# A change to a kernel

A Trainium2 kernel in raw Bass. Each change is traced through the code before it is run; then its result is given, and at the end why.

## The inputs

From the reference program:

~~~python
kernel_name = 'mk_xattn_ffn_d1_seqx_r4_f7fc60'
~~~

The reference program's inputs, by name, type and shape:

~~~text
x: float32 [4, 1024, 256]
ctx_768: float32 [4, 154, 192]
L0_xattn_Wq: float32 [256, 1024]
L0_xattn_Wk: float32 [192, 1024]
L0_xattn_Wv: float32 [192, 1024]
L0_xattn_Wo: float32 [1024, 256]
L0_xattn_bo: float32 [256]
L0_ffn_w_gate: float32 [704, 256]
L0_ffn_w_up: float32 [704, 256]
L0_ffn_w_down: float32 [256, 704]
~~~

## The kernel

This version passes the check below. Parts that the changes do not touch are left out, as marked.

~~~python
from contextlib import ExitStack
import concourse.bass as bass
from concourse import mybir
ALU = mybir.AluOpType
ACT = mybir.ActivationFunctionType
AX_X = mybir.AxisListType.X
F32 = mybir.dt.float32
F32R = mybir.dt.float32r
U32 = mybir.dt.uint32
P = 128
BLOCK = 16
EPS = 1e-5
EXPONENT = 0x7F800000
STEP = 1.5 * 2.0**22
TIES_DOWN = 1.0 - 2.0**-22
LEAST_SCALE = 1e-12
def xattn_ffn_kernel(nc: bass.Bass, x, ctx_768, Wq, Wk, Wv, Wo, bo, w_gate, w_up, w_down, out):
    NB, N, C = x.shape
    _, M, CC = ctx_768.shape
    INNER = Wq.shape[1]
    F = w_gate.shape[0]
    D = 64
    H = INNER // D
    SCALE = float(D) ** -0.5
    KT = C // P
    PAIRS = H // 2
    GROUPS = H // 4
    TILES = NB * N // P
    TPB = N // P
    PPB = TPB // 2
    SLOTS = PAIRS
    REM = 32
    MP = P + REM
    UM = 2 * M
    FT = -(-F // P)
    FP = FT * P
    Q = 4
    QF = F // Q
    QB = QF // BLOCK
    CTX_T = -(-NB * M // P)
    CH = CC // 2
# ... lines 42 to 46 left out
    with ExitStack() as stack:
        def sb(name, shape, dt=F32):
            return stack.enter_context(nc.sbuf_tensor(name, shape, dt))
        def sem(name):
            return stack.enter_context(nc.semaphore(name))
# ... lines 52 to 57 left out
        WGU = sb("WGU", [P, KT, 2, 2, F], F32R)
        WD = sb("WD", [P, FT, 2 * C], F32R)
        K_sb = [sb(f"K_{n}", [P, PAIRS, UM], F32R) for n in ("hi", "lo")]
        VT = sb("VT", [P, PAIRS, 2 * MP])
# ... lines 62 to 66 left out
        probs = sb("probs", [P, H, MP])
# ... lines 68 to 83 left out
        xqT = [sb(f"xqT_{n}", [P, KT, P], F32R) for n in ("hi", "lo")]
        eh = sb("eh", [P, FP])
        gu = sb("gu", [P, 2, QF])
        hn, hc = sb("hn", [P, FP]), sb("hc", [P, F])
        xc = hc[:, 0:C]
        hqT = [sb(f"hqT_{n}", [P, FT, P], F32R) for n in ("hi", "lo")]
        probs_rows = probs[:, :, :].rearrange("p h m -> p (h m)")
        Wq_raw = probs_rows[:, 0:KT * INNER].rearrange("p (k n) -> p k n", k=KT)
        VT_rows = VT[:, :, :].rearrange("p u n -> p (u n)")
        ctx_raw = VT_rows[:, 0:CTX_T * CC].rearrange("p (r c) -> p r c", r=CTX_T)
        RAW_IN = [0, 1, 2, 0, 1, 0, 3, 4]
        raw = [eh[:, :], y_xn[:, :], x1_both[:, :, :].rearrange("p i n -> p (i n)"), VT_rows[:, 0:FP], VT_rows[:, FP:2 * FP]]
        raw_c, raw_s = [hc, hn], [hsc[:, :], gu[:, 0, 0:F // BLOCK]]
        T, S, R = TILES - 1, TILES - 2, TILES - 3
        ehT, hnT, hcT = (probs_rows[:, i * FP:(i + 1) * FP] for i in range(3))
        hscT, hriT = (probs_rows[:, 3 * FP + i * F // BLOCK:3 * FP + (i + 1) * F // BLOCK] for i in range(2))
        hqTT = [q_sb[i][:, 0:3, :].rearrange("p u n -> p (u n)").rearrange("p (j n) -> p j n", n=P) for i in range(2)]
        H_PARTS = [(0, 2 * P), (2 * P, 4 * P), (4 * P, F)]
        H_QUARTER = [1, 2, 3]
        def bank(name):
            return stack.enter_context(nc.psum_tensor(name, [P, 512], F32))
        ps_t, ps_q, ps_o, ps_m = (bank(n) for n in ("ps_t", "ps_q", "ps_o", "ps_m"))
        ps_s = [bank("ps_s0"), bank("ps_s1")]
        ps_g = [bank("ps_g0"), bank("ps_g1")]
        ps_gT = ps_s + ps_g
        ps_hT = [ps_q, ps_s[0], ps_g[0]]
        ps_hq = [ps_t, ps_o]
        BANKS = {"q": ps_q, "0": ps_g[0], "1": ps_g[1], "t": ps_t, "o": ps_o}
        FIRST_K = "0"
        def ctx_bank(r):
            return (ps_s[0], ps_s[1], ps_g[0], ps_g[0], ps_m)[r][:, (r == 3) * 2 * P:(r == 3) * 2 * P + 2 * P]
        ld_ctx, ld_rest, ld_w, ld_wo, ld_bo = (sem(n) for n in ("ld_ctx", "ld_rest", "ld_w", "ld_wo", "ld_bo"))
        ld_wk, ld_wv = sem("ld_wk"), sem("ld_wv")
        ld_wq = [sem(f"ld_wq{i}") for i in range(4)]
# ... lines 118 to 121 left out
        pad_p, ident_p, pow_p, kpad_p = (sem(n) for n in ("pad_p", "ident_p", "pow_p", "kpad_p"))
        pre_mm, pre_ev, wq_hi, wq_lo, ppad_v = (sem(n) for n in ("pre_mm", "pre_ev", "wq_hi", "wq_lo", "ppad_v"))
        raw_v, raw_p, raw_mm, raw_hi, raw_lo = (sem(n) for n in ("raw_v", "raw_p", "raw_mm", "raw_hi", "raw_lo"))
        k_mm, k_hi, k_lo, v_mm, v_ev = (sem(n) for n in ("k_mm", "k_hi", "k_lo", "v_mm", "v_ev"))
        b_mm, b_hi, b_lo = sem("b_mm"), sem("b_hi"), sem("b_lo")
        ln1_v, ln1_p, xln1_a = sem("ln1_v"), sem("ln1_p"), sem("xln1_a")
        xT_mm, xT_hi, xT_lo = sem("xT_mm"), sem("xT_hi"), sem("xT_lo")
        q_mm, q_hi, q_lo = sem("q_mm"), sem("q_hi"), sem("q_lo")
        s_mm, max_v, exp_a, rsum_v, norm_p = (sem(n) for n in ("s_mm", "max_v", "exp_a", "rsum_v", "norm_p"))
        t_mm, pT_hi, pT_lo, o_mm = sem("t_mm"), sem("pT_hi"), sem("pT_lo"), sem("o_mm")
        xr_p, x1_v, ln2_v, ln2_p, xln2_a = (sem(n) for n in ("xr_p", "x1_v", "ln2_v", "ln2_p", "xln2_a"))
        xq_v, xq_p, xqT_mm, xqT_hi, xqT_lo = (sem(n) for n in ("xq_v", "xq_p", "xqT_mm", "xqT_hi", "xqT_lo"))
        gu_mm, th_a, silu_v, h_v = (sem(n) for n in ("gu_mm", "th_a", "silu_v", "h_v"))
        hq_v, hq_p, hqT_mm, hqT_hi, hqT_lo = (sem(n) for n in ("hq_v", "hq_p", "hqT_mm", "hqT_hi", "hqT_lo"))
        d_mm, y_a, y_v = sem("d_mm"), sem("y_a"), sem("y_v")
        am_v, hs_v, hr_v, hr_p, hd_v = (sem(n) for n in ("am_v", "hs_v", "hr_v", "hr_p", "hd_v"))
        hT_mm, hT_hi, hT_lo = sem("hT_mm"), sem("hT_hi"), sem("hT_lo")
        block = stack.enter_context(nc.Block())
        def some(count):
            return not isinstance(count, int) or count > 0
        def schedule(eng, step, finish, first=None):
            if first:
                first(0, ("start", 0))
            else:
                step(0, 0, before=False, gate=False, down=False, out_=False, setup=("start", 0))
            step(0, 1, gate=False, down=False, out_=False, setup=("settle", 0))
            step(1, 0, down=False, out_=False)
            step(1, 1, out_=False)
            step(2, 0)
            step(2, 1)
            for b in range(1, NB):
                step(b * PPB - 1, 0, setup=("v", b))
                step(b * PPB - 1, 1, setup=("k", b))
                step(b * PPB, 0, setup=("roll", b))
                step(b * PPB, 1, setup=("settle", b))
                for j in range(1, PPB - 1):
                    step(b * PPB + j, 0)
                    step(b * PPB + j, 1)
            end = TILES // 2
            step(end - 1, 0, ahead=False)
            step(end - 1, 1, ahead=False, queries=False)
            finish()
        Q_SLOTS = [{0: 4, 1: 5, 2: 6, 4: 7}, {0: 0, 1: 1, 3: 2, 6: 3}]
        def q_slots(t, par):
            return {k: k + 2 for k in range(PAIRS - 2)} if isinstance(t, int) and t == 0 else Q_SLOTS[par]
        def q_unit(t, par, k):
            return q_slots(t, par).get(k)
        JOBS = {
# ... lines 170 to 179 left out
        B_ORDER = [("A", 0), ("C", 0), ("D", 0), ("A", 1), ("C", 1), ("A", 2), ("C", 2), ("D", 1), ("A", 3), ("C", 3)]
        B_AT = {job: n for n, job in enumerate(B_ORDER)}
        B_JOBS = len(B_ORDER)
        B_NEED = [1, 3, 4, 5, 6, 8, 9, 10]
        KV = PAIRS // 2
        def xT_bank(setup):
            return ps_m if setup else ps_q
        def jobs_at(setup, k):
            return JOBS[setup[0]].get(k, []) if setup else []
        def jobs_before(setup, k):
            if not setup or k > 0:
                return jobs_at(setup, k - 1)
            kind, b = setup
            if kind == "roll":
                return JOBS["k"][SLOTS - 1]
            if kind == "settle":
                return JOBS["roll"][SLOTS - 1] if b > 0 else []
            return []
        def job_done(kind, i, b):
            if kind == "V":
                return v_ev, KV * b + i + 1
            if kind == "K":
                return k_lo, KV * b + i + 1
            return b_lo, B_JOBS * b + B_AT[kind, i] + 1
        DOWN = FT
        CHUNKS = FT + C // P
        RAW_N = [2 * C] * FT + [F] * (C // P)
        RAW_AT = [0, 1, 3, 5, 6, 8, 11, 14]
        TURN_AT = [3, 4, 5, 7, 9, 12, 14, 15, 18, 19]
        RAW_T = [0]
        for c in range(CHUNKS):
            RAW_T.append(RAW_T[-1] + (1 if c < DOWN else 2))
        RAW_LD = [16 * (2 if c < DOWN else 1) for c in range(CHUNKS)]
        def raw_loaded(c):
            return ld_raw[RAW_IN[c]], sum(RAW_LD[i] for i in range(c + 1) if RAW_IN[i] == RAW_IN[c])
        def chunk_of(n):
            return max(c for c in range(CHUNKS) if RAW_T[c] <= n)
        def turn_at(t, k, later):
            return TURN_AT.index(SLOTS * t + k - later) if isinstance(t, int) and SLOTS * t + k - later in TURN_AT else None
        def raw_at(t, k, later):
            return RAW_AT.index(SLOTS * t + k - later) if isinstance(t, int) and SLOTS * t + k - later in RAW_AT else None
        def blocks(u):
            return 3 if u % 2 else 2
        def b_at(u, j):
            return 5 * (u // 2) + 2 * (u % 2) + j
        def parts(ps, n):
            return ps[:, 0:n * P].rearrange("p (k n) -> p k n", n=P)
        def xT_all(part):
            return xT[part][:, :, :].rearrange("p k (i n) -> p (k i) n", n=P)
        def raw_dst(c, r, part):
            if c >= DOWN:
                o = part * C + (c - DOWN) * P
                return WD[:, 3 * r:3 * r + 3, o:o + P], parts(ps_m, 3)
            n = c * P
            rows = min(P, F - n)
            dst = WGU[:, :, part, :, n:n + rows].rearrange("p k g n -> p g k n")
            return dst, ps_m[:, :].rearrange("p (g k n) -> p g k n", g=2, k=KT)[:, :, :, 0:rows]
        def k_dst(part, i, s):
            return K_sb[part][D * s:D * s + D, 2 * i:2 * i + 2, s * M:(s + 1) * M]
        def pair_of(ps, n):
            return ps[:, 0:2 * n].rearrange("p (i n) -> p i n", i=2)
        def b_blocks(kind, i):
            if kind == "D":
                return [10 * i + 4, 10 * i + 9]
            return [5 * i + (2 if kind == "C" else 0) + n for n in range(2)]
        def b_dst(part, kind, i):
            first, second = b_blocks(kind, i)
            return B_sb[:, first:second + 1:second - first, part * C:(part + 1) * C]
        @block.sync
        def _(sp):
            def load_xa(par, rows):
                sp.dma_start(xa[par][:, :], x_rows[rows, :]).then_inc(ld_xa[par], 16)
            def load_xr(par, rows):
                sp.dma_start(xr[par][:, :], x_rows[rows, :]).then_inc(ld_xr[par], 16)
            def load_raw(c):
                into = raw[RAW_IN[c]]
                if c >= DOWN:
                    n = (c - DOWN) * P
                    sp.dma_start(into[:, 0:F], w_down[n:n + P, :]).then_inc(ld_raw[RAW_IN[c]], 16)
                else:
                    n = c * P
                    rows = min(P, F - n)
                    for i, w in enumerate((w_gate, w_up)):
                        sp.dma_start(into[0:rows, i * C:(i + 1) * C], w[n:n + rows, :])\
                          .then_inc(ld_raw[RAW_IN[c]], 16)
            def load_w(w):
                sp.dma_start(W_sb[:, :, :], w.rearrange("(k p) n -> p k n", p=CH)).then_inc(ld_w, 16)
            def load_w_cols(w, cols, done):
                sp.dma_start(W_sb[:, :, cols], w[:, cols].rearrange("(k p) n -> p k n", p=CH)).then_inc(done, 16)
# ... lines 269 to 305 left out
            def store(pair, par):
                t = 2 * pair + par
                sp.wait_ge(y_v, t + 1)
                sp.dma_start(out_rows[bass.ts(t, P), :], y[par]).then_inc(st_y[par], 16)
            def residual(pair, par):
                t = 2 * pair + par
                sp.wait_ge(x1_v, t - 1)
                load_xr(par, bass.ts(t, P))
            def ahead_io(pair):
                sp.wait_ge(xT_mm, pair + 2)
                for par in range(2):
                    load_xa(par, bass.ts(2 * pair + 4 + par, P))
            def pair_io(pair):
                residual(pair, 0)
                store(pair - 2, 0)
                residual(pair, 1)
                ahead_io(pair)
                store(pair - 2, 1)
# ... lines 324 to 372 left out
        def _(pool):
# ... lines 374 to 379 left out
            pool.memset(hn[:, F:FP], 0.0).then_inc(pad_p, 1)
            def fp4(v, c, scale, done, before, ready, stages=range(3)):
                b = v.rearrange("p (b k) -> p b k", k=BLOCK)
                for i in stages:
                    if i == 0:
                        pool.wait_ge(*ready)
                        pool.tensor_tensor(v, v, c, ALU.add).then_inc(done, 1)
                    else:
                        pool.wait_ge(done, before + i)
                    if i == 1:
                        pool.tensor_tensor(v, v, c, ALU.subtract).then_inc(done, 1)
                    if i == 2:
                        pool.tensor_tensor(b, b, scale.unsqueeze(2).to_broadcast(list(b.shape)), ALU.mult)\
                            .then_inc(done, 1)
            def rstd(mv, rs, nm, ready, done, before):
                pool.wait_ge(*ready)
                pool.tensor_tensor(rs, rs, mv[:, 1:2], ALU.add).then_inc(done, 1)
                pool.tensor_tensor(nm, mv[:, 0:1], minus, ALU.mult).then_inc(done, 1)
                pool.wait_ge(done, before + 2)
                pool.tensor_tensor(rs, rs, pow_arg, ALU.pow).then_inc(done, 1)
                pool.wait_ge(done, before + 3)
                pool.tensor_tensor(nm, nm, rs, ALU.mult).then_inc(done, 1)
            pool.wait_ge(pow_p, 2)
            for n in range(2):
# ... lines 404 to 407 left out
            def round_chunk(c, stages):
                n = RAW_N[c]
                fp4(raw[RAW_IN[c]][:, 0:n], raw_c[c % 2][:, 0:n], raw_s[c % 2][:, 0:n // BLOCK], raw_p, 3 * c,
                    (raw_v, 6 * c + 6), stages)
            def normalise(t, u):
                pool.wait_ge(rsum_v, PAIRS * t + u + 1)
                unit = probs[:, 2 * u:2 * u + 2, 0:M]
                pool.tensor_tensor(unit, unit, rsum[:, 2 * u:2 * u + 2].unsqueeze(2)
                                   .to_broadcast([P, 2, M]), ALU.mult).then_inc(norm_p, 1)
            def quantise_hidden(n, stages):
                fp4(hn[:, 0:F], hc[:, :], hsc[:, :], hq_p, 3 * n, (hq_v, 9 * n + 9), stages)
            def add_bias(t):
                pool.wait_ge(ld_xr[t % 2], 16 * (t // 2 + 1))
                if t == 0:
                    pool.wait_ge(ld_bo, 16)
                pool.tensor_tensor(xr[t % 2][:, :], xr[t % 2][:, :], bo_all[:, :], ALU.add).then_inc(xr_p, 1)
# ... lines 424 to 436 left out
            def scale_x(e):
                pool.wait_ge(xq_v, 6 * e + 4)
                xb = xn.rearrange("p (b k) -> p b k", k=BLOCK)
                pool.tensor_tensor(xb, xb, xri[:, :].unsqueeze(2).to_broadcast(list(xb.shape)), ALU.mult).then_inc(xq_p, 1)
            def step(pair, par, own=True, before=True, gate=True, down=True, out_=True, ahead=True, queries=True,
                     setup=None):
# ... lines 443 to 455 left out
                    if isinstance(t, int) and t == 1 and k == 0:
                        pool.wait_ge(b_mm, B_JOBS)
                        for c in range(DOWN, CHUNKS):
                            pool.memset(raw[RAW_IN[c]][:, F:FP], 0.0).then_inc(pad_p, 1)
                    if isinstance(t, int) and t == 4 and k == 5:
                        pool.wait_ge(raw_mm, RAW_T[CHUNKS])
                        pool.memset(VT[:, :, :], 0.0).then_inc(pad_p, 1)
                    if own and ahead and k == 3:
                        rstd(mv1, rs1, nm1, (ln1_v, 3 * t + 12), ln1_p, 4 * t + 12)
                    if before and k == 4:
                        rstd(mv2, rs2, nm2, (ln2_v, 3 * e + 3), ln2_p, 4 * e)
                    if before and k == 6:
                        scale_x(e)
                    if before and k == 7:
                        fp4(xn, xc, xsc[:, :], xq_p, 4 * e + 1, (xq_v, 6 * e + 6))
            def finish():
                normalise(T, PAIRS - 1)
                quantise_hidden(R, (0, 1))
                rstd(mv2, rs2, nm2, (ln2_v, 3 * T + 3), ln2_p, 4 * T)
                quantise_hidden(R, (2,))
                quantise_hidden(S, range(3))
                for i, (a, b) in enumerate(H_PARTS[:2]):
                    fp4(hnT[:, a:b], hcT[:, a:b], hscT[:, a // BLOCK:b // BLOCK], hr_p, 3 * i, (hr_v, 3 * i + 3))
            schedule(pool, step, finish, first)
        @block.scalar
        def _(act):
            def hi_part(dst, src, ready, done):
                act.wait_ge(*ready)
                act.activation(dst, src, ACT.Copy).then_inc(done, 1)
            def q_hi_part(pair, u):
                hi_part(q_sb[0][:, u, :], ps_q[:, 0:2 * P], (q_mm, PAIRS * pair + u + 1), q_hi)
            def take_hi(job, b):
                kind, i, bank_ = job
                if kind == "V":
                    act.wait_ge(v_mm, KV * b + i + 1)
                    if i == 0:
                        act.wait_ge(pad_p, 2 if b == 0 else 5)
                    for s in range(2):
                        h = slice(D * s, D * s + D)
                        ins = act.activation(VT[h, 2 * i:2 * i + 2, s * MP:s * MP + M],
                                             pair_of(BANKS[bank_], M)[h], ACT.Copy)
# ... lines 497 to 507 left out
            def layer_norm1_out(n, par):
                act.wait_ge(ln1_p, 4 * n + 4)
                act.activation(xa[par][:, :], xa[par][:, :], ACT.Identity, bias=nm1[:, :], scale=rs1[:, :])\
                   .then_inc(xln1_a, 1)
            def context(r):
                rows = min(P, NB * M - r * P)
                cols = slice(r * P, r * P + rows)
                act.activation(ctxT[:, :, cols], ctx_bank(r)[0:CH, :].rearrange("p (k n) -> p k n", k=2)[:, :, 0:rows],
                               ACT.Copy).then_inc(pre_ev, 1)
            def wq_hi_part(i):
                n = slice(i * 2 * P, (i + 1) * 2 * P)
                act.wait_ge(ld_wq[i], 16)
                act.activation(Wq_sb[0][:, :, n], Wq_raw[:, :, n], ACT.Copy, scale=SCALE).then_inc(wq_hi, 1)
            for i in range(4):
                cols = slice(i * 2 * P, (i + 1) * 2 * P)
# ... lines 523 to 536 left out
            def chunk_hi(n):
                c = chunk_of(n)
                hi_part(*raw_dst(c, n - RAW_T[c], 0), (raw_mm, n + 1), raw_hi)
            def weights_hi(t, u):
                if some(PAIRS * t + u - 1):
                    act.wait_ge(o_mm, PAIRS * t + u - 1)
                hi_part(pT[u % 2][0][:, 0:blocks(u), :], parts(ps_t, blocks(u)), (t_mm, PAIRS * t + u + 1), pT_hi)
            def exponentials(t, k):
                act.wait_ge(max_v, PAIRS * t + k + 1)
                for s in range(2):
                    h = 2 * k + s
                    ins = act.activation(probs[:, h, 0:M], ps_s[k % 2][:, s * M:(s + 1) * M], ACT.Exp,
                                         bias=negmax[:, h:h + 1], accum_out=sums[:, h:h + 1])
                ins.then_inc(exp_a, 1)
            def layer_norm2_out(e):
                act.wait_ge(ln2_p, 4 * e + 4)
                if some(e):
                    act.wait_ge(xqT_mm, e)
                act.activation(xn, x1[e % 2], ACT.Identity, bias=nm2[:, :], scale=rs2[:, :]).then_inc(xln2_a, 1)
            def first(t, setup):
                for k in range(SLOTS):
# ... lines 558 to 576 left out
            def step(pair, par, own=True, before=True, gate=True, down=True, out_=True, ahead=True, queries=True,
# ... lines 578 to 580 left out
                for k in range(SLOTS):
# ... lines 582 to 596 left out
                    if gate and 3 <= k < Q + 3:
# ... lines 598 to 603 left out
                        act.wait_ge(gu_mm, Q * f + q + 1)
                        act.activation(eh[:, quarter], ps_g[q % 2][:, 0:QF], ACT.Tanh, scale=0.5).then_inc(th_a, 1)
                    if before and k == 5:
                        layer_norm2_out(e)
# ... lines 608 to 613 left out
                    if down and k == 2:
                        at = pair - 2 + par
                        act.wait_ge(x1_v, d + 1)
                        if some(at):
                            act.wait_ge(st_y[1 - par], 16 * at)
                        act.activation(y[1 - par], x1[1 - par], ACT.Copy).then_inc(y_a, 1)
            def tanh_gate(n, q, eh_, bank_):
                quarter = slice(q * QF, (q + 1) * QF)
                act.wait_ge(gu_mm, Q * n + q + 1)
                act.activation(eh_[:, quarter], bank_[:, 0:QF], ACT.Tanh, scale=0.5).then_inc(th_a, 1)
            def finish():
                for u in range(PAIRS - 3, PAIRS):
                    weights_hi(T, u)
                hi_part(xqT[0][:, :, :], parts(ps_m, KT), (xqT_mm, S + 1), xqT_hi)
                act.wait_ge(x1_v, R + 1)
                act.wait_ge(st_y[R % 2], 16 * (R // 2))
                act.activation(y[R % 2], x1[R % 2], ACT.Copy).then_inc(y_a, 1)
                act.wait_ge(hq_v, 9 * R + 7)
                for q in range(2):
                    tanh_gate(S, q, eh, ps_g[q % 2])
                act.wait_ge(ln2_p, 4 * T + 4)
                act.wait_ge(xqT_mm, T)
                act.activation(xn, x1[T % 2], ACT.Identity, bias=nm2[:, :], scale=rs2[:, :]).then_inc(xln2_a, 1)
                for q in range(2, Q):
                    tanh_gate(S, q, eh, ps_g[q % 2])
                for r in range(2):
                    hi_part(hqT[0][:, 3 * r:3 * r + 3, :], parts(ps_hq[r], 3), (hqT_mm, 2 * R + r + 1), hqT_hi)
                hi_part(xqT[0][:, :, :], parts(ps_q, KT), (xqT_mm, T + 1), xqT_hi)
                for q in range(Q):
                    tanh_gate(T, q, ehT, ps_gT[q])
                for r in range(2):
                    hi_part(hqT[0][:, 3 * r:3 * r + 3, :], parts(ps_hq[r], 3), (hqT_mm, 2 * S + r + 1), hqT_hi)
                for i in range(3):
                    hi_part(hqTT[0][:, 2 * i:2 * i + 2, :], parts(ps_hT[i], 2), (hT_mm, i + 1), hT_hi)
            schedule(act, step, finish, first)
        @block.vector
        def _(dve):
            def lo_part(dst, src, hi, ready, done):
                dve.wait_ge(*ready)
                dve.tensor_tensor(dst, src, hi.bitcast(F32), ALU.subtract).then_inc(done, 1)
            def q_lo_part(pair, u):
                lo_part(q_sb[1][:, u, :], ps_q[:, 0:2 * P], q_sb[0][:, u, :], (q_hi, PAIRS * pair + u + 1), q_lo)
            def take_lo(job, b):
                kind, i, bank_ = job
                if kind == "K":
                    dve.wait_ge(k_hi, KV * b + i + 1)
                    for s in range(2):
                        h = slice(D * s, D * s + D)
                        ins = dve.tensor_tensor(k_dst(1, i, s), pair_of(BANKS[bank_], M)[h],
                                                k_dst(0, i, s).bitcast(F32), ALU.subtract)
                    ins.then_inc(k_lo, 1)
                if kind in ("A", "C", "D"):
                    lo_part(b_dst(1, kind, i), pair_of(BANKS[bank_], C), b_dst(0, kind, i),
                            (b_hi, job_done(kind, i, b)[1]), b_lo)
            def stats(src, st, mv, rs, ready, v, before):
                dve.wait_ge(*ready)
                dve.bn_stats(st, src).then_inc(v, 1)
                dve.wait_ge(v, before + 1)
                dve.memset(rs, EPS).then_inc(v, 1)
                dve.bn_aggr(mv, st).then_inc(v, 1)
            def largest(src, am, v):
                dve.tensor_reduce(am, src.rearrange("p (b k) -> p b k", k=BLOCK), AX_X, ALU.max,
                                  apply_absolute_value=True).then_inc(v, 1)
            def fp4_scales(am, sc, ri, v, before):
                dve.wait_ge(v, before + 1)
                dve.tensor_scalar(sc, am, 1.0 / 6.0, LEAST_SCALE, ALU.mult, ALU.max).then_inc(v, 1)
                dve.wait_ge(v, before + 2)
                dve.reciprocal(ri, sc).then_inc(v, 1)
            def scaled(dst, src, ri, v, before):
                b = src.rearrange("p (b k) -> p b k", k=BLOCK)
                dve.wait_ge(v, before + 3)
                dve.scalar_tensor_tensor(dst.rearrange("p (b k) -> p b k", k=BLOCK), b, TIES_DOWN,
                                         ri.unsqueeze(2).to_broadcast(list(b.shape)), ALU.mult, ALU.mult)\
                    .then_inc(v, 1)
            def power(n_, c, ready, v):
                dve.wait_ge(*ready)
                dve.tensor_scalar(c.bitcast(U32), n_.bitcast(U32), EXPONENT, None, ALU.bitwise_and).then_inc(v, 1)
            def rounder(c, v, before):
                dve.wait_ge(v, before + 5)
                dve.tensor_scalar(c, c, STEP, STEP, ALU.mult, ALU.max).then_inc(v, 1)
            def layer_norm1(n, par, pairs):
                if some(n):
                    dve.wait_ge(xln1_a, n)
                stats(xa[par][:, :], st1, mv1, rs1, (ld_xa[par], 16 * pairs), ln1_v, 3 * n)
            def wq_lo_part(i):
                n = slice(i * 2 * P, (i + 1) * 2 * P)
                dve.wait_ge(wq_hi, i + 1)
                dve.scalar_tensor_tensor(Wq_sb[1][:, :, n], Wq_raw[:, :, n], SCALE, Wq_sb[0][:, :, n].bitcast(F32),
                                         ALU.mult, ALU.subtract).then_inc(wq_lo, 1)
            def chunk_scales(c):
                dve.wait_ge(*raw_loaded(c))
                nb = RAW_N[c] // BLOCK
                if c >= 2:
                    dve.wait_ge(raw_p, 3 * (c - 1))
                largest(raw[RAW_IN[c]][:, 0:RAW_N[c]], hri[:, 0:nb], raw_v)
                fp4_scales(hri[:, 0:nb], raw_s[c % 2][:, 0:nb], hri[:, 0:nb], raw_v, 6 * c)
            def chunk_divide(c):
                n = RAW_N[c]
                v = raw[RAW_IN[c]][:, 0:n]
                scaled(v, v, hri[:, 0:n // BLOCK], raw_v, 6 * c)
            def chunk_rounder(c):
                n = RAW_N[c]
                v = raw[RAW_IN[c]][:, 0:n]
                power(v, raw_c[c % 2][:, 0:n], (raw_v, 6 * c + 4), raw_v)
                rounder(raw_c[c % 2][:, 0:n], raw_v, 6 * c)
            def chunk_lo(n):
                c = chunk_of(n)
                (hi, src), (lo, _) = raw_dst(c, n - RAW_T[c], 0), raw_dst(c, n - RAW_T[c], 1)
                lo_part(lo, src, hi, (raw_hi, n + 1), raw_lo)
# ... lines 723 to 734 left out
            def weights_lo(t, u):
                n = blocks(u)
                lo_part(pT[u % 2][1][:, 0:n, :], parts(ps_t, n), pT[u % 2][0][:, 0:n, :],
                        (pT_hi, PAIRS * t + u + 1), pT_lo)
            def invert_sums(t, u):
                dve.wait_ge(exp_a, PAIRS * t + u + 1)
                dve.reciprocal(rsum[:, 2 * u:2 * u + 2], sums[:, 2 * u:2 * u + 2]).then_inc(rsum_v, 1)
            def silu(n, q):
                quarter = slice(q * QF, (q + 1) * QF)
                dve.wait_ge(th_a, Q * n + q + 1)
                dve.scalar_tensor_tensor(gu[:, q % 2, :], eh[:, quarter], 1.0, ps_g[q % 2][:, 0:QF],
                                         ALU.add, ALU.mult).then_inc(silu_v, 1)
            def hidden(n, q):
                quarter = slice(q * QF, (q + 1) * QF)
                dve.wait_ge(silu_v, Q * n + q + 1)
                dve.scalar_tensor_tensor(eh[:, quarter], ps_g[q % 2][:, QF:2 * QF], 0.5, gu[:, q % 2, :],
                                         ALU.mult, ALU.mult).then_inc(h_v, 1)
            def largest_score(t, k):
                dve.wait_ge(s_mm, PAIRS * t + k + 1)
                dve.tensor_reduce(negmax[:, 2 * k:2 * k + 2],
                                  ps_s[k % 2][:, 0:UM].rearrange("p (h m) -> p h m", h=2),
                                  AX_X, ALU.max, negate=True).then_inc(max_v, 1)
            def x_scales(e):
                dve.wait_ge(xln2_a, e + 1)
                if some(e):
                    dve.wait_ge(xq_p, 4 * e)
                largest(xn, xri[:, :], xq_v)
                fp4_scales(xri[:, :], xsc[:, :], xri[:, :], xq_v, 6 * e)
                dve.wait_ge(xq_v, 6 * e + 3)
                dve.tensor_scalar(xri[:, :], xri[:, :], TIES_DOWN, None, ALU.mult).then_inc(xq_v, 1)
            def first(t, setup):
                for k in range(SLOTS):
# ... lines 767 to 788 left out
            def step(pair, par, own=True, before=True, gate=True, down=True, out_=True, ahead=True, queries=True,
# ... lines 790 to 792 left out
                for k in range(SLOTS):
# ... lines 794 to 855 left out
                    if gate and 4 <= k < Q + 4:
                        q = k - 4
                        dve.wait_ge(h_v, Q * f + q + 1)
                        largest(eh[:, q * QF:(q + 1) * QF], hri[:, q * QB:(q + 1) * QB], hq_v)
                    if before and k == 6:
                        if down:
                            dve.wait_ge(hq_p, 3 * d + 2)
                        if isinstance(t, int) and t == 1:
                            dve.wait_ge(raw_p, 3 * 6 + 2)
                        power(xn, xc, (xq_p, 4 * e + 1), xq_v)
                        rounder(xc, xq_v, 6 * e)
                    if gate and k == 7:
                        if some(f):
                            dve.wait_ge(hq_p, 3 * f)
                        fp4_scales(hri[:, :], hsc[:, :], hri[:, :], hq_v, 9 * f + 3)
            def gate_by_up(n, q, eh_, bank_):
                quarter = slice(q * QF, (q + 1) * QF)
                dve.wait_ge(th_a, Q * n + q + 1)
                dve.scalar_tensor_tensor(gu[:, q % 2, :], eh_[:, quarter], 1.0, bank_[:, 0:QF],
                                         ALU.add, ALU.mult).then_inc(silu_v, 1)
                dve.wait_ge(silu_v, Q * n + q + 1)
                dve.scalar_tensor_tensor(eh_[:, quarter], bank_[:, QF:2 * QF], 0.5, gu[:, q % 2, :],
                                         ALU.mult, ALU.mult).then_inc(h_v, 1)
            def largest_of(n, q, eh_, ri, v):
                dve.wait_ge(h_v, Q * n + q + 1)
                largest(eh_[:, q * QF:(q + 1) * QF], ri[:, q * QB:(q + 1) * QB], v)
            def round_fp4(v, c, scale, ready, done, before):
                b = v.rearrange("p (b k) -> p b k", k=BLOCK)
                dve.wait_ge(*ready)
                dve.tensor_tensor(v, v, c, ALU.add).then_inc(done, 1)
                dve.wait_ge(done, before + 1)
                dve.tensor_tensor(v, v, c, ALU.subtract).then_inc(done, 1)
                dve.wait_ge(done, before + 2)
                dve.tensor_tensor(b, b, scale.unsqueeze(2).to_broadcast(list(b.shape)), ALU.mult).then_inc(done, 1)
            def hidden_lo(n, r):
                lo_part(hqT[1][:, 3 * r:3 * r + 3, :], parts(ps_hq[r], 3), hqT[0][:, 3 * r:3 * r + 3, :],
                        (hqT_hi, 2 * n + r + 1), hqT_lo)
            def hidden_part(i):
                a, b = H_PARTS[i]
                ba, bb = a // BLOCK, b // BLOCK
                dve.wait_ge(am_v, H_QUARTER[i] + 1)
                dve.tensor_scalar(hscT[:, ba:bb], hriT[:, ba:bb], 1.0 / 6.0, LEAST_SCALE, ALU.mult, ALU.max)\
                   .then_inc(hs_v, 1)
                dve.wait_ge(hs_v, 2 * i + 1)
                dve.reciprocal(hriT[:, ba:bb], hscT[:, ba:bb]).then_inc(hs_v, 1)
                dve.wait_ge(hs_v, 2 * i + 2)
                scaled(hnT[:, a:b], ehT[:, a:b], hriT[:, ba:bb], hr_v, 3 * (i - 1))
                power(hnT[:, a:b], hcT[:, a:b], (hr_v, 3 * i + 1), hr_v)
                rounder(hcT[:, a:b], hr_v, 3 * (i - 1))
                if i == 2:
                    round_fp4(hnT[:, a:b], hcT[:, a:b], hscT[:, ba:bb], (hr_v, 3 * i + 3), hd_v, 0)
            def hidden_part_lo(i):
                lo_part(hqTT[1][:, 2 * i:2 * i + 2, :], parts(ps_hT[i], 2), hqTT[0][:, 2 * i:2 * i + 2, :],
                        (hT_hi, i + 1), hT_lo)
            def add_y(n, bank_):
                dve.wait_ge(d_mm, n + 1)
                dve.tensor_tensor(x1[n % 2], x1[n % 2], bank_[:, 0:C], ALU.add).then_inc(y_v, 1)
            def finish():
                invert_sums(T, PAIRS - 1)
# ... lines 915 to 930 left out
                dve.tensor_tensor(x1[T % 2], xr[T % 2][:, :], ps_o[:, 0:C], ALU.add).then_inc(x1_v, 1)
                dve.wait_ge(xln2_a, T)
                stats(x1[T % 2], st2, mv2, rs2, (x1_v, T + 1), ln2_v, 3 * T)
                for q in range(2):
                    gate_by_up(S, q, eh, ps_g[q % 2])
                largest_of(S, 0, eh, hri, hq_v)
                dve.wait_ge(xln2_a, T + 1)
                dve.wait_ge(xq_p, 4 * T)
                largest(xn, xri[:, :], xq_v)
                fp4_scales(xri[:, :], xsc[:, :], xri[:, :], xq_v, 6 * T)
                scaled(xn, xn, xri[:, :], xq_v, 6 * T)
                dve.wait_ge(hq_p, 3 * R + 2)
                power(xn, xc, (xq_v, 6 * T + 4), xq_v)
                rounder(xc, xq_v, 6 * T)
                round_fp4(xn, xc, xsc[:, :], (xq_v, 6 * T + 6), xq_v, 6 * T + 6)
                gate_by_up(S, 2, eh, ps_g[0])
                lo_part(xqT[1][:, :, :], parts(ps_q, KT), xqT[0][:, :, :], (xqT_hi, T + 1), xqT_lo)
                gate_by_up(S, 3, eh, ps_g[1])
                for q in range(1, Q):
                    largest_of(S, q, eh, hri, hq_v)
                dve.wait_ge(hq_p, 3 * S)
                fp4_scales(hri[:, :], hsc[:, :], hri[:, :], hq_v, 9 * S + 3)
                hidden_lo(R, 0)
                dve.wait_ge(hqT_mm, 2 * S)
                scaled(hn[:, 0:F], eh[:, 0:F], hri[:, :], hq_v, 9 * S + 3)
                power(hn[:, 0:F], hc[:, :], (hq_v, 9 * S + 7), hq_v)
                rounder(hc[:, :], hq_v, 9 * S + 3)
                hidden_lo(R, 1)
                for q in range(2):
                    gate_by_up(T, q, ehT, ps_gT[q])
                    largest_of(T, q, ehT, hriT, am_v)
                hidden_part(0)
                gate_by_up(T, 2, ehT, ps_gT[2])
                largest_of(T, 2, ehT, hriT, am_v)
                hidden_part(1)
                dve.wait_ge(d_mm, R + 1)
                dve.wait_ge(y_a, R + 1)
                dve.tensor_tensor(y[R % 2], y[R % 2], ps_m[:, 0:C], ALU.add).then_inc(y_v, 1)
                for r in range(2):
                    hidden_lo(S, r)
                gate_by_up(T, 3, ehT, ps_gT[3])
                largest_of(T, 3, ehT, hriT, am_v)
                hidden_part_lo(0)
                hidden_part(2)
                for i in range(1, 3):
                    hidden_part_lo(i)
                add_y(S, ps_m)
                add_y(T, ps_s[1])
            schedule(dve, step, finish, first)
        @block.tensor
        def _(pe):
            m_before = [None]
            def m_free(otherwise, mine):
                wait = (m_before[0] if isinstance(mine[1], int) else None) or otherwise
                if wait:
                    pe.wait_ge(*wait)
                m_before[0] = mine if isinstance(mine[1], int) else None
            def transposes(src, n, done, into=ps_m):
                for j in range(n):
                    ins = pe.transpose(into[:, j * P:(j + 1) * P], src[:, j * P:(j + 1) * P], ident[:, :])
                if done is not None:
                    ins.then_inc(done, 1)
            def both_transposes(ps):
                for k in range(KT):
                    for i in range(2):
                        ins = pe.transpose(ps[:, (2 * k + i) * P:(2 * k + i + 1) * P],
                                           xa[i][:, k * P:(k + 1) * P], ident[:, :])
                ins.then_inc(xT_mm, 1)
            held = {}
            def free(name):
                if name in held:
                    pe.wait_ge(*held.pop(name))
            def project(ps, w, i, b, done):
                for n in range(2):
                    u = 2 * i + n
                    for half in range(2):
                        ins = pe.matmul(ps[:, n * M:(n + 1) * M], w[:, half, u * P:(u + 1) * P], ctxT[:, half, bass.ts(b, M)],
                                        start=(half == 0), stop=(half == 1))
                ins.then_inc(done, 1)
            def b_block(ps, block):
                u, at = block // 5 * 2, block % 5 * P
                pieces = [(u, at, 0, P)] if at < 2 * P else [(u + 1, at - 2 * MP, 0, P)]
                if block % 5 == 2:
                    pieces = [(u, at, 0, D), (u + 1, 0, D, D)]
                for u, at, row, rows in pieces:
                    ins = pe.matmul(ps[row:row + rows, :], VT[:, u, at:at + rows], Wo_sb[:, u, :],
                                    start=True, stop=True)
                return ins
# ... lines 1019 to 1059 left out
            def context_transposes(tiles):
                for r in tiles:
                    rows = min(P, NB * M - r * P)
                    for k in range(2):
                        ins = pe.transpose(ctx_bank(r)[0:CH, k * P:k * P + rows], ctx_raw[0:rows, r, k * CH:(k + 1) * CH],
                                           ident[0:rows, 0:rows])
                    ins.then_inc(pre_mm, 1)
            def warm(n):
                for _ in range(n):
                    pe.matmul(ps_q[:, 0:P], ident[:, :], ident[:, :], start=True, stop=True)
# ... lines 1070 to 1080 left out
            def chunk_transposes(n):
                c = chunk_of(n)
                pe.wait_ge(raw_p, 3 * c + 3)
                if c == DOWN:
                    pe.wait_ge(pad_p, 4)
                m_free(None, (raw_lo, n + 1))
                transposes(raw[RAW_IN[c]][:, 3 * (n - RAW_T[c]) * P:], 4 if c < DOWN else 3, raw_mm)
            def scores(t, pair, par, u, setup):
                pe.wait_ge(q_lo, PAIRS * pair + u + 1)
                if setup and setup[0] in ("start", "roll"):
                    pe.wait_ge(k_lo, KV * setup[1] + u // 2 + 1)
                if some(PAIRS * t + u - 1):
                    pe.wait_ge(exp_a, PAIRS * t + u - 1)
                terms = ((1, 0), (0, 1), (0, 0))
                for i, (a, b) in enumerate(terms):
                    ins = pe.matmul(ps_s[u % 2][:, 0:UM], q_sb[a][:, u, par * P:(par + 1) * P], K_sb[b][:, u, :],
                                    start=(i == 0), stop=(i == len(terms) - 1))
                ins.then_inc(s_mm, 1)
            def turn_probs(t, u):
                pe.wait_ge(norm_p, PAIRS * t + u + 1)
                if some(PAIRS * t + u):
                    pe.wait_ge(pT_lo, PAIRS * t + u)
                else:
                    free("t")
                for j in range(blocks(u)):
                    at = b_at(u, j) * P
                    ins = pe.transpose(ps_t[:, j * P:(j + 1) * P], probs_rows[:, at:at + P], ident[:, :])
                ins.then_inc(t_mm, 1)
# ... lines 1109 to 1124 left out
            def gate_up(f, q):
                free(str(q % 2))
                if q == 0:
                    pe.wait_ge(xqT_lo, f + 1)
                if some(Q * f + q - 1):
                    pe.wait_ge(h_v, Q * f + q - 1)
                if isinstance(f, int) and f == 0:
                    pe.wait_ge(raw_lo, RAW_T[-(-(q + 1) * QF // P)])
                gate_terms(ps_g[q % 2], q)
            def gate_terms(ps, q):
                hi, lo = xqT
                terms = [(x_, a, k) for k in range(KT) for x_, a in ((hi, 0), (hi, 1), (lo, 0))]
                for i, (x_, a, k) in enumerate(terms):
                    ins = pe.matmul(ps[:, 0:2 * QF], x_[:, k, :], WGU[:, k, a, :, q * QF:(q + 1) * QF],
                                    start=(i == 0), stop=(i == len(terms) - 1))
                ins.then_inc(gu_mm, 1)
            def down_product(d, otherwise):
                m_free(otherwise, (y_v, d + 1))
                pe.wait_ge(hqT_lo, 2 * d + 2)
                if isinstance(d, int) and d == 0:
                    pe.wait_ge(raw_lo, RAW_T[CHUNKS])
                down_terms(ps_m, *hqT, range(FT)).then_inc(d_mm, 1)
            def down_terms(ps, hi, lo, blocks_):
                for j in blocks_:
                    w = WD[:, j, :]
                    pe.matmul(ps[:, 0:C], lo[:, j, :], w[:, 0:C], start=(j == 0), stop=False)
                    pe.matmul(ps[:, 0:C], hi[:, j, :], w[:, C:2 * C], start=False, stop=False)
                    ins = pe.matmul(ps[:, 0:C], hi[:, j, :], w[:, 0:C], start=False, stop=(j == FT - 1))
                return ins
            def busy(ps, n):
                for _ in range(n):
                    pe.matmul(ps[:, 0:C], Wq_sb[0][:, 0, 0:P], Wq_sb[0][:, 0, 0:C], start=True, stop=True)
            def step(pair, par, own=True, before=True, gate=True, down=True, out_=True, ahead=True, queries=True,
# ... lines 1158 to 1161 left out
                for k in range(SLOTS):
# ... lines 1163 to 1176 left out
                    if down and k in (4, 5):
                        r = k - 4
                        if r == 0:
                            pe.wait_ge(hq_p, 3 * d + 3)
                        m_free((xqT_lo, e) if r == 0 else (hqT_lo, 2 * d + 1), (hqT_lo, 2 * d + r + 1))
                        transposes(hn[:, 3 * r * P:3 * (r + 1) * P], 3, hqT_mm)
# ... lines 1183 to 1195 left out
                    if kind == "v" and k < 2:
                        pe.wait_ge(h_v, Q * f)
                    if kind == "k" and k == 7 or kind == "roll" and k >= 6:
                        pe.wait_ge(h_v, Q * f + (Q if k == 7 else Q - 1))
                    if kind in ("v", "k", "start", "roll"):
                        made = [u + 1 for at, u in q_slots(t, par).items() if at <= k]
# ... lines 1202 to 1212 left out
            def part_transposes(i):
                if i < 2:
                    pe.wait_ge(hr_p, 3 * i + 3)
                else:
                    pe.wait_ge(hd_v, 3)
                a = H_PARTS[i][0]
                transposes(hnT[:, a:a + 2 * P], 2, hT_mm, ps_hT[i])
            def finish():
                attend(T, PAIRS - 4, None)
                turn_probs(T, PAIRS - 2)
                attend(T, PAIRS - 3, None)
                turn_probs(T, PAIRS - 1)
                pe.wait_ge(xq_p, 4 * S + 4)
                m_free((y_v, R), (xqT_lo, S + 1))
                transposes(xn, KT, xqT_mm)
                attend(T, PAIRS - 2, None)
                attend(T, PAIRS - 1, None)
                for q in range(Q):
                    gate_up(S, q)
                pe.wait_ge(hq_p, 3 * R + 3)
                pe.wait_ge(pT_lo, PAIRS * TILES)
                pe.wait_ge(x1_v, T + 1)
                for r in range(2):
                    transposes(hn[:, 3 * r * P:3 * (r + 1) * P], 3, hqT_mm, ps_hq[r])
                busy(ps_m, 8)
                pe.wait_ge(xq_v, 6 * T + 9)
                pe.wait_ge(q_lo, PAIRS * TILES // 2)
                transposes(xn, KT, xqT_mm, ps_q)
                pe.wait_ge(xqT_lo, T + 1)
                pe.wait_ge(exp_a, PAIRS * TILES)
                for q in range(Q):
                    if q >= 2:
                        pe.wait_ge(h_v, Q * S + q + 1)
                    gate_terms(ps_gT[q], q)
                down_product(R, (xqT_lo, S + 1))
                pe.wait_ge(hq_p, 3 * S + 3)
                pe.wait_ge(hqT_lo, 2 * R + 2)
                for r in range(2):
                    transposes(hn[:, 3 * r * P:3 * (r + 1) * P], 3, hqT_mm, ps_hq[r])
                pe.wait_ge(xqT_lo, T + 1)
                part_transposes(0)
                pe.wait_ge(h_v, Q * T + 2)
                busy(ps_s[1], 16)
                m_free(None, (y_v, S + 1))
                pe.wait_ge(hqT_lo, 2 * S + 2)
                down_terms(ps_m, *hqT, range(FT)).then_inc(d_mm, 1)
                pe.wait_ge(hT_lo, 1)
                down_terms(ps_s[1], *hqTT, range(2))
                for i in range(1, 3):
                    pe.wait_ge(h_v, Q * T + 2 * i - 1)
                    part_transposes(i)
                for i in range(1, 3):
                    pe.wait_ge(hT_lo, i + 1)
                    ins = down_terms(ps_s[1], *hqTT, range(2 * i, 2 * i + 2))
                ins.then_inc(d_mm, 1)
            schedule(pe, step, finish)
            assert m_before[0] is not None
_INS = ['x', 'ctx_768', 'L0_xattn_Wq', 'L0_xattn_Wk', 'L0_xattn_Wv', 'L0_xattn_Wo', 'L0_xattn_bo',
        'L0_ffn_w_gate', 'L0_ffn_w_up', 'L0_ffn_w_down']
_OUTS = [((4, 1024, 256), 'float32')]
def kernel(**inputs):
# ... lines 1274 to 1279 left out
    for name in _INS:
        a = _np.ascontiguousarray(inputs[name])
        arrays[f"in_{name}_dram"] = a
        args.append(nc.dram_tensor(f"in_{name}_dram", a.shape, _mybir.dt.from_np(a.dtype), kind="ExternalInput").ap())
    for i, (shape, dtype) in enumerate(_OUTS):
        dt = _mybir.dt.from_np(_np.dtype(dtype))
        args.append(nc.dram_tensor(f"out_{i}_dram", shape, dt, kind="ExternalOutput").ap())
# ... lines 1287 to 1290 left out
~~~

## The check

Each version is built for the chip and then run in the instruction-level simulator with its race detector on. The run must end, and the outputs must be finite and agree with the reference within bounds. A version can fail by a data race, a semaphore race, a deadlock, NaN or inf, wrong values, a read of memory that it has not written, or a refusal by the build. The simulator fills memory that was never written with NaN and refuses most reads of bytes that still belong to an earlier tile.

## Change 1, to the kernel above

~~~diff
--- before.py
+++ after.py
@@ -97,6 +97,8 @@
         T, S, R = TILES - 1, TILES - 2, TILES - 3
         ehT, hnT, hcT = (probs_rows[:, i * FP:(i + 1) * FP] for i in range(3))
         hscT, hriT = (probs_rows[:, 3 * FP + i * F // BLOCK:3 * FP + (i + 1) * F // BLOCK] for i in range(2))
+        hq_raw = [hnT[:, 0:3 * P], hnT[:, 3 * P:6 * P], hc[:, 0:3 * P]]
+        upS = [hcT[:, i * QF:(i + 1) * QF] for i in range(2)]
         hqTT = [q_sb[i][:, 0:3, :].rearrange("p u n -> p (u n)").rearrange("p (j n) -> p j n", n=P) for i in range(2)]
         H_PARTS = [(0, 2 * P), (2 * P, 4 * P), (4 * P, F)]
         H_QUARTER = [1, 2, 3]
@@ -135,6 +137,7 @@
         hq_v, hq_p, hqT_mm, hqT_hi, hqT_lo = (sem(n) for n in ("hq_v", "hq_p", "hqT_mm", "hqT_hi", "hqT_lo"))
         d_mm, y_a, y_v = sem("d_mm"), sem("y_a"), sem("y_v")
         am_v, hs_v, hr_v, hr_p, hd_v = (sem(n) for n in ("am_v", "hs_v", "hr_v", "hr_p", "hd_v"))
+        up_a, raw_hq_a = sem("up_a"), sem("raw_hq_a")
         hT_mm, hT_hi, hT_lo = sem("hT_mm"), sem("hT_hi"), sem("hT_lo")
         block = stack.enter_context(nc.Block())
         def some(count):
@@ -468,14 +471,27 @@
                         scale_x(e)
                     if before and k == 7:
                         fp4(xn, xc, xsc[:, :], xq_p, 4 * e + 1, (xq_v, 6 * e + 6))
+            def hidden_lo(n, r, done_hi):
+                pool.wait_ge(raw_hq_a, n + 1)
+                pool.wait_ge(hqT_hi, done_hi)
+                pool.tensor_tensor(hqT[1][:, 3 * r:3 * r + 3, :], hq_raw[n].rearrange("p (k n) -> p k n", n=P),
+                                   hqT[0][:, 3 * r:3 * r + 3, :].bitcast(F32), ALU.subtract).then_inc(hqT_lo, 1)
             def finish():
                 normalise(T, PAIRS - 1)
                 quantise_hidden(R, (0, 1))
                 rstd(mv2, rs2, nm2, (ln2_v, 3 * T + 3), ln2_p, 4 * T)
                 quantise_hidden(R, (2,))
+                for q in range(2, Q):
+                    pool.wait_ge(up_a, q - 1)
+                    pool.wait_ge(silu_v, Q * S + q + 1)
+                    pool.tensor_tensor(eh[:, q * QF:(q + 1) * QF], upS[q % 2], gu[:, q % 2, :], ALU.mult).then_inc(h_v, 1)
+                for r in range(2):
+                    hidden_lo(r, r, 2 * R + r + 1)
                 quantise_hidden(S, range(3))
                 for i, (a, b) in enumerate(H_PARTS[:2]):
                     fp4(hnT[:, a:b], hcT[:, a:b], hscT[:, a // BLOCK:b // BLOCK], hr_p, 3 * i, (hr_v, 3 * i + 3))
+                    if i == 0:
+                        hidden_lo(2, 0, 2 * S + 1)
             schedule(pool, step, finish, first)
         @block.scalar
         def _(act):
@@ -636,13 +652,18 @@
                 act.activation(xn, x1[T % 2], ACT.Identity, bias=nm2[:, :], scale=rs2[:, :]).then_inc(xln2_a, 1)
                 for q in range(2, Q):
                     tanh_gate(S, q, eh, ps_g[q % 2])
+                    act.activation(upS[q % 2], ps_g[q % 2][:, QF:2 * QF], ACT.Copy, scale=0.5).then_inc(up_a, 1)
                 for r in range(2):
                     hi_part(hqT[0][:, 3 * r:3 * r + 3, :], parts(ps_hq[r], 3), (hqT_mm, 2 * R + r + 1), hqT_hi)
+                    act.activation(hq_raw[r], ps_hq[r][:, 0:3 * P], ACT.Copy).then_inc(raw_hq_a, 1)
                 hi_part(xqT[0][:, :, :], parts(ps_q, KT), (xqT_mm, T + 1), xqT_hi)
                 for q in range(Q):
                     tanh_gate(T, q, ehT, ps_gT[q])
                 for r in range(2):
                     hi_part(hqT[0][:, 3 * r:3 * r + 3, :], parts(ps_hq[r], 3), (hqT_mm, 2 * S + r + 1), hqT_hi)
+                    if r == 0:
+                        act.wait_ge(hq_p, 3 * S + 3)
+                        act.activation(hq_raw[2], ps_hq[0][:, 0:3 * P], ACT.Copy).then_inc(raw_hq_a, 1)
                 for i in range(3):
                     hi_part(hqTT[0][:, 2 * i:2 * i + 2, :], parts(ps_hT[i], 2), (hT_mm, i + 1), hT_hi)
             schedule(act, step, finish, first)
@@ -868,11 +889,14 @@
                         if some(f):
                             dve.wait_ge(hq_p, 3 * f)
                         fp4_scales(hri[:, :], hsc[:, :], hri[:, :], hq_v, 9 * f + 3)
-            def gate_by_up(n, q, eh_, bank_):
+            def gate_factor(n, q, eh_, bank_):
                 quarter = slice(q * QF, (q + 1) * QF)
                 dve.wait_ge(th_a, Q * n + q + 1)
                 dve.scalar_tensor_tensor(gu[:, q % 2, :], eh_[:, quarter], 1.0, bank_[:, 0:QF],
                                          ALU.add, ALU.mult).then_inc(silu_v, 1)
+            def gate_by_up(n, q, eh_, bank_):
+                quarter = slice(q * QF, (q + 1) * QF)
+                gate_factor(n, q, eh_, bank_)
                 dve.wait_ge(silu_v, Q * n + q + 1)
                 dve.scalar_tensor_tensor(eh_[:, quarter], bank_[:, QF:2 * QF], 0.5, gu[:, q % 2, :],
                                          ALU.mult, ALU.mult).then_inc(h_v, 1)
@@ -943,20 +967,22 @@
                 power(xn, xc, (xq_v, 6 * T + 4), xq_v)
                 rounder(xc, xq_v, 6 * T)
                 round_fp4(xn, xc, xsc[:, :], (xq_v, 6 * T + 6), xq_v, 6 * T + 6)
-                gate_by_up(S, 2, eh, ps_g[0])
+                dve.wait_ge(up_a, 1)
+                gate_factor(S, 2, eh, ps_g[0])
                 lo_part(xqT[1][:, :, :], parts(ps_q, KT), xqT[0][:, :, :], (xqT_hi, T + 1), xqT_lo)
-                gate_by_up(S, 3, eh, ps_g[1])
+                dve.wait_ge(up_a, 2)
+                gate_factor(S, 3, eh, ps_g[1])
                 for q in range(1, Q):
                     largest_of(S, q, eh, hri, hq_v)
                 dve.wait_ge(hq_p, 3 * S)
                 fp4_scales(hri[:, :], hsc[:, :], hri[:, :], hq_v, 9 * S + 3)
-                hidden_lo(R, 0)
                 dve.wait_ge(hqT_mm, 2 * S)
                 scaled(hn[:, 0:F], eh[:, 0:F], hri[:, :], hq_v, 9 * S + 3)
                 power(hn[:, 0:F], hc[:, :], (hq_v, 9 * S + 7), hq_v)
                 rounder(hc[:, :], hq_v, 9 * S + 3)
-                hidden_lo(R, 1)
                 for q in range(2):
+                    if q == 0:
+                        dve.wait_ge(h_v, Q * S + Q)
                     gate_by_up(T, q, ehT, ps_gT[q])
                     largest_of(T, q, ehT, hriT, am_v)
                 hidden_part(0)
@@ -966,8 +992,7 @@
                 dve.wait_ge(d_mm, R + 1)
                 dve.wait_ge(y_a, R + 1)
                 dve.tensor_tensor(y[R % 2], y[R % 2], ps_m[:, 0:C], ALU.add).then_inc(y_v, 1)
-                for r in range(2):
-                    hidden_lo(S, r)
+                hidden_lo(S, 1)
                 gate_by_up(T, 3, ehT, ps_gT[3])
                 largest_of(T, 3, ehT, hriT, am_v)
                 hidden_part_lo(0)
~~~

### Trace

**1. The hunks, in order.**
- Names: `hq_raw` aliases `hnT[:, 0:384]`, `hnT[:, 384:768]` and `hc[:, 0:384]`. `upS` aliases two quarters at the front of `hcT`.
- Semaphores: `up_a` and `raw_hq_a` are added.
- Pool `finish`: two multiplies into `eh` incrementing `h_v`, then `hidden_lo(0..1)` for tile R, and `hidden_lo(2)` for tile S, half 0.
- Act `finish`: up copies from `ps_g`, and raw copies from `ps_t`/`ps_o` (and later `ps_t` again).
- Vector: `gate_factor` is split out of `gate_by_up`. `up_a` waits and one `h_v` wait are added. `hidden_lo(R,0)`, `hidden_lo(R,1)` and `hidden_lo(S,0)` are removed.

**2. Sizes.** `RAW_IN` has 8 entries and C=256, so CHUNKS = FT+2 = 8 and FT = 6. F lies in 641..768 and must divide by 64. The pad memset `hn[:, F:FP]` needs F<FP, so F=704, FP=768, QF=176. With SLOTS=8 there are 16 heads. `hnT` is then probs columns 768:1536 and `hcT` is 1536:2304. `upS` covers `hcT` 0:352. `hc` is 704 wide, so `hc[:, 0:384]` fits. All slices are in bounds.

**3. Is probs free when Act writes `upS[0]`?** Act follows `tanh_gate(S,2)`, which waits `gu_mm` 4S+3. PE issues that product after `turn_probs(T, PAIRS-1)`, and the Trainium skill's TensorE page states that matmuls start and complete in program order. The probs reads are finished, and `normalise` comes before them.

**4. The up path, q=2.** Act runs tanh, then copies `ps_g[0][:, 176:352]` times 0.5 and raises `up_a` to 1. Vector waits `up_a` 1 before reading `ps_g[0]`, so the two do not meet in that bank. Pool waits `up_a` 1 and `silu_v` 4S+3, then writes `eh` 352:528 and raises `h_v` to 4S+3. For q=3 the values are `up_a` 2, `silu_v` 4S+4 and `h_v` 4S+4, on `ps_g[1]`. PE reuses `ps_g[0]` for tile T after `h_v` 4S+3, and that chain carries both readers. The product is the same, since 0.5 is exact. Pool touches only SBUF here.

**5. `h_v` with two incrementers.** Could Pool's S,2 increment stand in for Vector's S,1? Pool needs `silu_v` 4S+3, from a Vector instruction queued behind the S,1 product on a strict FIFO queue. Vector's next increment, T,0, follows `wait_ge(h_v, Q * S + Q)`. The order is fixed.

**6. Reuse of `gu` and `upS`.** T,0 writes `gu[:,0]` after `h_v` 4S+4, so Pool has read it. `power` in `hidden_part(0)` writes `hcT[:, 0:256]` after that same wait. Both closed.

**7. Cycles?** Pool in order: quantise R, rstd, two multiplies, lo R0, lo R1, quantise S. The multiplies need Act's S,2 and S,3 work, which needs PE `gate_up(S,3)`, which needs `h_v` 4S+2 from Vector. Lo R0 needs `raw_hq_a` 1 and `hqT_hi` 2R+1, which need PE's `hn` transposes after `hq_p` 3R+3, already issued by Pool. Quantise S needs `hq_v` 9S+9, and Vector reaches it without `hqT_lo`. Act's wait on `hq_p` 3S+3 was already implied by PE's transposes. No cycle.

**8. Who may overwrite `hq_raw[0]` = `hnT[:, 0:384]`?** Readers: Pool `hidden_lo(0, 0, 2R+1)` reads 0:384, and `hidden_lo(1, ...)` reads 384:768. Writers: Vector `hidden_part(0)` runs `scaled(hnT[:, a:b], ...)` on 0:256, and `hidden_part(1)` on 256:512. Is Vector held until Pool has read?
- The latest Pool-sourced waits on Vector: `hq_p` 3S (=3R+3), raised before the multiplies, and `h_v` 4S+4, raised by the q=3 multiply. Both come before `hidden_lo(0)` in Pool's queue.
- `wait_ge(hqT_mm, 2 * S)` is PE's transposes of tile R, not the lo subtraction.
- `gate_by_up(T,0)` and `(T,1)` wait `th_a` 4T+1 and 4T+2. Act raises these after its two raw copies, so the copies are ordered. Act waits on no `hqT_lo` there, nor on any Pool semaphore raised later.
- Those tanhs need PE `gate_terms` 0 and 1, which wait `xqT_lo` T+1 (Vector) and `exp_a`. For q=2 and 3 PE waits `h_v` 4S+3 and 4S+4. PE's wait on `hqT_lo` 2R+2 sits in `down_product(R)`, after all four.
- Inside `hidden_part(0)` the waits are `am_v` 2, `hs_v` 1 and 2, and `hr_v` at 3*(-1)+3 = 0. The first two are Vector's own, and the last is empty.

No path leads from Pool's lo R0 read to Vector's write of 0:256. In the version before, these subtractions read PSUM on Vector itself and never touched `hnT`.

**9. Part 1 and part 2.** `hidden_part(1)` writes 256:512, crossing both raw buffers, and also comes before `dve.wait_ge(d_mm, R + 1)`. It is unordered too. `hidden_part(2)` follows `d_mm` R+1, which carries `hqT_lo` 2R+2, so it is ordered.

**10. Could an omitted line supply the edge?** Vector's omitted `finish` lines come before `stats` of tile T. Pool's `rstd` of T needs those statistics and precedes `hidden_lo(0)`. A wait there on the lo would be circular, so it cannot exist in a passing order. All of Vector's lines from there to `hidden_part(1)` are printed.

**11. Remaining places.** `hq_raw[2]` in `hc` is written after `hq_p` 3S+3, so Pool has stopped reading `hc`. PE rewrites `ps_t` after `hqT_lo` 2R+2, which implies the raw copy. The S halves raise `hqT_lo` from two engines, and PE waits for the full 2S+2. The raw copy of half 1 leaves finite values in `hnT` 704:768. They meet `WD` rows made from `raw[:, F:FP]`, memset to zero, so they add nothing.

**12. Weighing.** In time, Vector has several 704-wide passes before `hidden_part(0)`, so Pool may well have read first and the values may be right. That is distance, not an order. A detector that follows semaphores sees a Pool read and a Vector write of `hnT[:, 0:256]` with nothing between them. Deadlock, bank conflicts and the shared counters all closed. The forecast is a data race on `hnT`, met first at `hidden_part(0)`.

Verdict before the run: it fails with a data race (chance of passing: 10 in 100).

### Result

The version failed with a data race.

~~~text
RaceCondition: Single-core race (core 0)
WRITE(probs) without proper synchronization with prior op READ(probs) which is Pool instruction #805, but this WRITE is only synchronized with Pool instructions through #804.
Prior Instruction I-1937 :  PL TensorTensor wait:S[hqT_hi]>=59 out=[dt.float32r@hqT_lo_set:[[768, 128], [1, 384]]] in=[dt.float32@probs_set+768:[[2560, 128], [1, 384]], dt.float32@hqT_hi_set:[[768, 128], [1, 384]]] op=AluOpType.subtract  update:S[hqT_lo]++1
Current Instruction I-9224 : DVE TensorScalarPtr wait:S[hr_v]>=0 out=[dt.float32@probs_set+768:[[2560, 128], [1, 256]]] in=[dt.float32@probs_set:[[2560, 128], [1, 256]], 0.9999997615814209, dt.float32@probs_set+2348:[[2560, 128], [1, 16], [0, 16]]] op0=AluOpType.mult reverse0=False op1=AluOpType.mult reverse1=False apply_transpose=False is_tensor_scalar_addr=False is_scalar_tensor_tensor=True is_tensor_tensor_scan=False negate_second_output=False  update:S[hr_v]++1
~~~

## Trying a fix

Steps 8 and 9 found this. Pool #805, waiting `hqT_hi` 59 = 2R+1 with R = 29, is `hidden_lo(0, ...)`; DVE I-9224 is `scaled` in `hidden_part(0)`. Vector needs `hqT_lo` 2R+2 there, which covers both raw buffers before either part overwrites them.

~~~diff
--- before.py
+++ after.py
@@ -986,4 +986,5 @@
                     gate_by_up(T, q, ehT, ps_gT[q])
                     largest_of(T, q, ehT, hriT, am_v)
+                dve.wait_ge(hqT_lo, 2 * R + 2)
                 hidden_part(0)
                 gate_by_up(T, 2, ehT, ps_gT[2])
~~~

Both Pool reads of `hnT` now precede `hidden_part(0)` and `hidden_part(1)`. Those reads need Act's R copies and Vector products queued before the wait, so no cycle appears. Later `hqT_lo` increments are safe: Pool's S half follows its counted ones, Vector's S half follows the wait. The remaining risk is a second fault hidden behind the first, in the shared `h_v` or the `hc` buffer; both look ordered. Chance of passing: 89 in 100.

The patched version passed the check.

The run confirms that the one wait closes the race; the version was not run on a chip. The patch cures the fault and keeps the subtractions on Pool. It orders a little more than needed: `hidden_part(0)` writes only columns 0:256 of `hnT`, so `2 * R + 1` would do there and `2 * R + 2` before `hidden_part(1)`. What it gives up is the overlap of `hidden_part(0)` with `hidden_lo(1, ...)`.

## Why change 1 failed

The rule is that a buffer's next writer, when it runs on another engine than an earlier reader, needs a wait or a chain of waits that leads back to that reader; it follows from the code and the message. The Trainium skill's architecture page calls unsynchronised access to one memory by parallel engines a real hazard, so a chip could form wrong low parts whenever Pool is late (not run). Before the change Vector subtracted from PSUM itself, and the subtraction did not touch `hnT`.

The trace in hindsight. The forecast was right. Step 8 decided it, by finding that the latest Pool results that Vector waits for before the write all come ahead of `hidden_lo(0, ...)` in Pool's queue. Its list of waits inside `hidden_part(0)` is short of two: `power` waits `hr_v` 1 and `rounder` waits `hr_v` 2. Both count Vector's own increments and follow the racing write, so the verdict is untouched.

The message bears out step 2's sizes: a `probs` row of 2560, `hnT` at offset 768, and 2348 = 2304 + 44, which fits F = 704.

Step 9's second pair, `hidden_part(1)` over both raw buffers, is not named by the message but follows from the printed lines; the patched version orders it by the same wait. Step 10 touched left-out lines but argued from their position. The patched version, which adds only one wait, supports the closings in steps 4 to 7 and 11 as far as the simulator goes.

To carry over. When an operation moves to another engine and reads a staged copy inside a reused buffer, check that the buffer's next writer waits, directly or through a chain of waits, for that new reader, and not only for earlier results of its engine.
